# A change to a kernel

A Trainium2 kernel in raw Bass. Each change is traced through the code before it is run; then its result is given, and at the end why.

## The inputs

From the reference program:

~~~python
kernel_name = 'mk_xattn_seq_d2_seqx_r4_65af5c'
~~~

The reference program's inputs, by name, type and shape:

~~~text
x: float32 [4, 1024, 256]
ctx_1024: float32 [4, 154, 256]
L0_xattn_Wq1: float32 [256, 256]
L0_xattn_Wkv1: float32 [256, 512]
L0_xattn_Wo1: float32 [256, 256]
L0_xattn_bo1: float32 [256]
L0_xattn_Wq2: float32 [256, 256]
L0_xattn_Wkv2: float32 [256, 512]
L0_xattn_Wo2: float32 [256, 256]
L0_xattn_bo2: float32 [256]
L0_xattn_Wff1: float32 [256, 2048]
L0_xattn_bff1: float32 [2048]
L0_xattn_Wff2: float32 [1024, 256]
L0_xattn_bff2: float32 [256]
L0_xattn_ln1_s: float32 [256]
L0_xattn_ln1_b: float32 [256]
L0_xattn_ln2_s: float32 [256]
L0_xattn_ln2_b: float32 [256]
L0_xattn_ln3_s: float32 [256]
L0_xattn_ln3_b: float32 [256]
L1_xattn_Wq: float32 [256, 256]
L1_xattn_bq: float32 [256]
L1_xattn_Wk: float32 [256, 256]
L1_xattn_bk: float32 [256]
L1_xattn_Wv: float32 [256, 256]
L1_xattn_bv: float32 [256]
~~~

## The kernel

This version passes the check below. Parts that the changes do not touch are left out, as marked.

~~~python
from contextlib import ExitStack
import concourse.bass as bass
from concourse import mybir
F32 = mybir.dt.float32
BF16 = mybir.dt.bfloat16
F32R = mybir.dt.float32r
ALU = mybir.AluOpType
ACT = mybir.ActivationFunctionType
AX_X = mybir.AxisListType.X
P = 128
B, S, D = 4, 1024, 256
H, DH = 16, 16
KD = D // P
CTX = 154
CT = CTX // 2
NCT = B * 2
CH = 256
TT = CH // P
NCH = B * S // CH
G = 4
W = P // G
VW = DH + 1
HG = H // G
CPB = S // CH
NU = NCH * HG
KT = S // P
SLOTS = HG * KT
PAIRS = G * TT
FF = 4 * D
FM = FF // P
PR2 = 5
# ... lines 32 to 34 left out
PART_AT = ((0, 1, 2), (2, 1, 0))
STACK = ((0, 1, 0), (1, 2, 2))
ROWS = 6 * DH
# ... lines 38 to 51 stand in the diff
def max_tiles(place):
# ... lines 53 to 61 stand in the diff
    ctx = ExitStack()
    with ctx:
# ... lines 64 to 67 left out
        def sem(name):
            return ctx.enter_context(nc.semaphore(name))
# ... lines 70 to 80 left out
        wq1 = sb("wq1", [P, KD, D])
        wkv1 = sb("wkv1", [P, KD, 2 * D])
# ... lines 83 to 94 left out
        bff1 = cols[:, 0:2 * FM]
# ... lines 96 to 110 left out
        pre_x = sb("pre_x", [P, TT, D])
# ... lines 112 to 115 left out
        pre_yT = sb("pre_yT", [P, KD, CH])
        qk_parts = [sb(f"qk_parts{i}", [P, 3, KD * CH], BF16) for i in range(2)]
        qk_f = [sb(f"qk_f{i}", [P, KD * CH]) for i in range(2)]
# ... lines 119 to 130 left out
        q2st_full = sb("q2st", [P, H, CH], BF16)
        q2st = q2st_full[0:ROWS + SHIFT, :, :]
        k2st = sb("k2st", [ROWS + SHIFT, H, CTX], BF16)
# ... lines 134 to 138 left out
        mx2 = sb("mx2", [P, H, TT])
        sh2_hi = sb("sh2_hi", [H * TT, P], BF16)
        sh2_lo = sb("sh2_lo", [H * TT, P], BF16)
        probs2_full = sb("probs2", [P, PR2, 2 * CH])
        probs2 = probs2_full[0:CT, :, :]
# ... lines 144 to 146 left out
        hT = sb("hT", [P, FM, CH])
# ... lines 148 to 179 left out
        ps_max = [ps(f"ps_max{i}", [P, 512]) for i in range(2)]
        ps_s = [ps(f"ps_s{i}", [P, 512]) for i in range(2)]
        ps_o = ps("ps_o", [P, 512])
# ... lines 183 to 191 stand in the diff
        s_const = sem("setup_constants")
# ... lines 193 to 223 left out
        a_T = sem("pre_turned")
        a_y = sem("pre_y")
        a_p = [sem("pre_q"), sem("pre_k")]
        a_f = [sem("pre_q_copied"), sem("pre_k_copied")]
        a_hi = [sem("pre_q_hi"), sem("pre_k_hi")]
        a_rest = [sem("pre_q_rest"), sem("pre_k_rest")]
        a_mid = [sem("pre_q_mid"), sem("pre_k_mid")]
# ... lines 231 to 237 stand in the diff
        g_mt = sem("att_max_tile")
# ... lines 239 to 252 left out
        c_xb = [sem(f"{c}_x_bias") for c in ("mid", "last", "last_end")]
        c_den = [sem(f"{c}_den_loaded") for c in ("mid", "last")]
        c_rd = [sem(f"{c}_inv_den") for c in ("mid", "last")]
        c_inv = [sem(f"{c}_inv_stored") for c in ("mid", "last")]
        c_on = [sem(f"{c}_o_normed") for c in ("mid", "last")]
        c_wo = [sem(f"{c}_wo") for c in ("mid", "last")]
        c_x = [sem(f"{c}_x") for c in ("mid", "last", "last_end")]
        c_st = [sem(f"{c}_stats") for c in ("mid", "last")]
        c_mv = [sem(f"{c}_mean_var") for c in ("mid", "last")]
        c_ve = [sem(f"{c}_var_eps") for c in ("mid", "last")]
        c_rs = [sem(f"{c}_rstd") for c in ("mid", "last")]
        c_xn = [sem(f"{c}_normalised") for c in ("mid", "last")]
        c_T = [sem(f"{c}_turned") for c in ("mid", "last", "last_end")]
        c_y = [sem(f"{c}_y") for c in ("mid", "last", "last_end")]
# ... lines 267 to 269 left out
        c_q2f = sem("mid_q2_copied")
# ... lines 271 to 277 left out
        c_mx = sem("cross_max")
# ... lines 279 to 283 left out
        c_e = sem("cross_exp")
        c_av = sem("cross_pv")
        c_o = sem("cross_o_copied")
# ... lines 287 to 292 left out
        c_h = sem("last_hidden")
# ... lines 294 to 304 left out
        Q2F = 6
        def q2_heads(f):
            h0 = 3 * (f % Q2F)
            return f // Q2F, h0, min(3, H - h0)
# ... lines 309 to 337 stand in the diff
        block = ctx.enter_context(nc.Block())
        @block.sync
        def _(sp):
# ... lines 341 to 348 left out
            at = 0
# ... lines 350 to 369 left out
            def context():
# ... lines 371 to 379 left out
                for i in range(2):
                    span = slice(i * B * CTX // 2, (i + 1) * B * CTX // 2)
                    sp.dma_start(m_s[D:D + 1, span], m_bias[i]).then_inc(s_store, 16)
                sp.wait_ge(s_v2c, NCT)
                sp.dma_start(v2_s.rearrange("(c p) n -> p c n", p=CT), v2_all).then_inc(s_store, 16)
                sp.wait_ge(s_vpb, NCT)
                sp.dma_start(vp_s.rearrange("(c p) n -> p c n", p=CT), vp_all).then_inc(s_store, 16)
                sp.wait_ge(s_store, 9 * 16)
# ... lines 388 to 405 stand in the diff
                yield
            def load_stack(unit):
# ... lines 408 to 414 stand in the diff
                    sp.dma_start(kst[0:3 * DH, heads, :], parts_s[1].rearrange(
                        "(b a j x) k s -> b a k x j s", b=B, a=2, j=G)[b, a, k]).then_inc(g_stack[g], 16)
# ... lines 417 to 449 left out
            def mid(o):
# ... lines 451 to 454 left out
                for i in range(2):
                    sp.wait_ge(g_ost[i], (o + 1) * HG // 2 * 16)
# ... lines 457 to 461 left out
                store_inv(0, rows)
# ... lines 463 to 470 stand in the diff
                yield
            def load_cross(o):
                b = o // (S // CH)
                sp.wait_ge(c_s, o * H)
                sp.wait_ge(c_q2st, (o + 1) * 16)
                q2, k2 = [x.rearrange("x (e k) s -> x e (k s)", k=KD) for x in (q2st, k2st[:, :, :])]
                sp.dma_start(q2[0:3 * DH, :, :], q2_s.rearrange("(o e x) k s -> o x e (k s)", o=NCH, e=H // KD)[o]
                             ).then_inc(c_q2stack, 16)
                sp.dma_start(k2[0:3 * DH, :, :], k2_s.rearrange("(e x) b n -> b x e n", e=H // KD)[b]
                             ).then_inc(c_kv, 16)
                for i in range(3):
                    rows = slice((3 + i) * DH, (4 + i) * DH)
                    sp.dma_start(q2[rows, :, :], q2_s.rearrange(
                        "(o e d t) k s -> o t d e (k s)", o=NCH, e=H // KD, t=3)[o, STACK[0][i]]
                                 ).then_inc(c_q2stack, 16)
                    sp.dma_start(k2[rows, :, :], k2_s.rearrange(
                        "(e d t) b n -> b t d e n", e=H // KD, t=3)[b, STACK[1][i]]).then_inc(c_kv, 16)
# ... lines 488 to 504 stand in the diff
                sp.wait_ge(c_o, o * 4 + 2 * e + 2)
                sp.dma_start(o2_s.rearrange("(o e g p) s -> o e p g s", e=2, g=2, p=P)[o, e],
                             o2_sb[:, e, :].rearrange("p (g s) -> p g s", g=2)).then_inc(c_ost, 16)
            def last(o):
# ... lines 509 to 515 left out
                sp.dma_start(m3[:, :, :], m_s[0:D, :].rearrange("(k p) (b n) -> b p k n", p=P, b=B)[b]).then_inc(c_o2, 16)
                sp.wait_ge(c_av3, o)
                sp.dma_start(vp[:, :, :], vp_s.rearrange("(b a p) n -> b p a n", b=B, p=CT)[b]).then_inc(c_o2, 16)
                yield
                sp.wait_ge(c_rd[1], o + 1)
                store_inv(1, rows)
# ... lines 522 to 529 stand in the diff
                yield
            def store_o(unit):
                sp.wait_ge(g_o, unit + 1)
                sp.dma_start(o1_s[unit * P:(unit + 1) * P, :], o_sb[:, unit % 2, :]).then_inc(g_ost[unit % 2], 16)
# ... lines 534 to 541 stand in the diff
                        heads = slice(unit % HG * G, (unit % HG + 1) * G)
                        for row_, part in ((ROWS, sh_hi), (ROWS + 1, sh_lo)):
                            sp.dma_start(qst[row_:row_ + 1, heads, :].rearrange("a j (q p) -> a (j q) p", p=P),
                                         part[:, :]).then_inc(g_shl, 16)
                def att_work(slot, place):
                    done = first + slot // KT - 1
# ... lines 548 to 562 stand in the diff
                load_values(0, g)
            context()
            run(body, range(MAX_LAG, NIT))
            sp.wait_ge(c_outst, NCH * 16)
        @block.gpsimd
        def _(pool):
# ... lines 569 to 602 left out
            def parts(x, part, at, copied, hi_ready, rest_ready, mid_ready, lo_ready, count):
                hi, mid, lo = [part[:, i, :] for i in at]
                pool.wait_ge(hi_ready, count)
                pool.wait_ge(copied, count)
                nc.gpsimd.tensor_tensor(x[:, :], x[:, :], hi, ALU.subtract).then_inc(rest_ready, 1)
                pool.wait_ge(rest_ready, count)
                nc.gpsimd.tensor_copy(mid, x[:, :]).then_inc(mid_ready, 1)
# ... lines 610 to 660 stand in the diff
        @block.scalar
        def _(act):
            act.wait_ge(s_colT, 1)
            nc.scalar.copy(cols[:, :], ps_o[:, 0:2 * FM + 8 * KD]).then_inc(s_cols, 1)
            act.wait_ge(s_cols, 1)
            act.wait_ge(s_const, 6)
            def context():
# ... lines 668 to 676 left out
                for f in range(4):
                    k, span = f // 2, slice((f % 2) * half, (f % 2 + 1) * half)
# ... lines 679 to 685 left out
                for g in range(2 * KD + 2):
                    k, span = g // 2, slice((g % 2) * half, (g % 2 + 1) * half)
# ... lines 688 to 699 left out
                for i in range(KD * FF1_PIECES):
                    nc.scalar.copy(*ff1_piece(wff1[0], i)).then_inc(s_ffhi, 1)
            def affine(dst, src, layer, done):
                for k in range(KD):
# ... lines 704 to 756 stand in the diff
                        nc.scalar.copy(o2_sb[:, g // 2, (g % 2) * CH:(g % 2 + 1) * CH],
# ... lines 758 to 773 stand in the diff
                                         bias=b_tanh[:, m:m + 1]).then_inc(c_th, 1)
# ... lines 775 to 785 stand in the diff
                    nc.scalar.activation(p3[:, i, :], ps_last[:, i * CH:i * CH + CTX], ACT.Exp,
                                         bias=nm3[:, i:i + 1], accum_out=sum3[:, i:i + 1]).then_inc(c_e3, 1)
# ... lines 788 to 795 stand in the diff
                def exp_tile(step, pair):
# ... lines 797 to 799 left out
                    nc.scalar.activation(probs[:, step % 2, 2 * pair:2 * pair + 2, :].rearrange("p j q -> p (j q)"),
                                         ps_s[pair][:, :], ACT.Exp, scale=SCALE).then_inc(g_e, 1)
# ... lines 802 to 805 left out
                def att_work(slot, place):
# ... lines 807 to 812 left out
                    if slot % KT == 0 and slot and place == SUB - 1:
                        o_copy(step // KT - 1)
# ... lines 815 to 821 stand in the diff
        @block.vector
        def _(dve):
            def context():
                for tile in (kst, k2st):
                    nc.vector.memset(tile[ROWS:ROWS + SHIFT, :, :], 1.0).then_inc(s_ones, 1)
# ... lines 827 to 847 left out
            def normalise(dst, x, mean_var, rstd_, done):
                for i in range(TT):
# ... lines 850 to 863 stand in the diff
            def norm_o(which, sums, invs):
# ... lines 865 to 867 left out
            def residual(which, dst, bank, x, o):
                dve.wait_ge(c_xb[which], o + 1)
                nc.vector.tensor_tensor(dst[:, :, :].rearrange("p i d -> p (i d)"), bank[:, :],
# ... lines 871 to 883 stand in the diff
                residual(0, x1[o % 2], ps_pre, x0, o)
                stats(x1[o % 2], st[0], mv[0], c_st[0], c_mv[0], o * 2)
# ... lines 886 to 914 stand in the diff
                stats(x2, st[1], mv[1], c_st[1], c_mv[1], o * 2)
# ... lines 916 to 923 left out
                for m in range(FM):
                    dve.wait_ge(c_th, o * FM + m + 1)
                    dve.wait_ge(c_gb, o * FM + m + 1)
# ... lines 927 to 940 stand in the diff
                                        AX_X, ALU.max).then_inc(c_mx3, 1)
                dve.wait_ge(c_mx3, o + 1)
                nc.vector.tensor_scalar(nm3[:, :], mx3[:, :], -1.0, None, ALU.mult).then_inc(c_nm3, 1)
                yield
# ... lines 945 to 957 stand in the diff
                dve.wait_ge(hi_done, count)
# ... lines 959 to 966 stand in the diff
                        negative(ps_max[0][0:PAIRS, 0:P], sh_hi, sh_lo, g_shi, g_slo, unit)
                    if not 0 <= unit < NU:
                        return
                    for i in range(max_tiles(place - 1), max_tiles(place)):
                        dve.wait_ge(g_mt, unit * 2 * PAIRS + i + 1)
                        nc.vector.tensor_reduce(mxh[:, i // 2, i % 2:i % 2 + 1], ps_max[i % 2][:, :], AX_X,
                                                ALU.max).then_inc(g_mx, 1)
                    if place == MAX_PAIRED:
# ... lines 975 to 981 stand in the diff
        @block.tensor
        def _(pe):
            mm = nc.tensor.matmul
            pe.wait_ge(s_load, N_FIRST * 16)
            pe.wait_ge(s_const, 2)
            nc.tensor.transpose(ps_o[:, 0:2 * FM + 8 * KD], cols_n, ident[0:2 * FM + 8 * KD, 0:2 * FM + 8 * KD]
                                ).then_inc(s_colT, 1)
# ... lines 989 to 994 stand in the diff
                    for k in range(KD):
                        last = nc.tensor.transpose(ps_w[c % 3][:, k * P:k * P + CT], ctx_n[:, c, k * P:(k + 1) * P],
# ... lines 997 to 1007 left out
                for f in range(4):
                    m, span = f // 2, slice((f % 2) * half, (f % 2 + 1) * half)
# ... lines 1010 to 1044 left out
            def turn(bank, x):
                for k in range(KD):
                    for i in range(TT):
                        last = nc.tensor.transpose(bank[:, k * CH + i * P:k * CH + (i + 1) * P],
                                                   x[:, i, k * P:(k + 1) * P], ident[:, :])
                return last
            def project(bank, w, y):
                for m in range(KD):
                    for k in range(KD):
                        last = mm(bank[:, m * CH:(m + 1) * CH], w[:, k, m * P:(m + 1) * P], y[:, k, :],
                                  start=(k == 0), stop=(k == KD - 1))
                return last
            def project_rows(bank, y, w):
                for i in range(TT):
                    for k in range(KD):
                        last = mm(bank[:, i * D:(i + 1) * D], y[:, k, i * P:(i + 1) * P], w[:, k, :],
# ... lines 1061 to 1143 stand in the diff
                                last = mm(ps_cross[j * W:j * W + VW, 0:CH],
                                          v2[:, a, i * VW:(i + 1) * VW], probs2[:, i % PR2, a * CH:(a + 1) * CH],
                                          start=(a == 0), stop=(a == 1), tile_position=(0, j * W))
# ... lines 1147 to 1173 stand in the diff
                    yield
                pe.wait_ge(c_h, (o + 1) * FM)
                for q in range(4):
                    i = q // 2
                    for m in range((q % 2) * FM // 2, (q % 2 + 1) * FM // 2):
                        last = mm(ps_last[:, i * D:(i + 1) * D], hT[:, m, i * P:(i + 1) * P], wff2[:, m, :],
                                  start=(m == 0), stop=(m == FM - 1))
# ... lines 1181 to 1187 stand in the diff
                pe.wait_ge(c_y[2], o + 1)
                for i in range(TT):
# ... lines 1190 to 1192 left out
# ... lines 1193 to 1199 stand in the diff
                        last = nc.tensor.transpose(ps_last[0:CT, a * CH + i * P:a * CH + (i + 1) * P],
# ... lines 1201 to 1204 left out
                for i in range(TT):
                    for a in range(2):
                        last = mm(ps_last[:, i * D:(i + 1) * D], p3T[:, a, i * P:(i + 1) * P], vp[:, a, :],
# ... lines 1208 to 1218 stand in the diff
                    if not 0 <= unit < NU:
                        return
                    c, g = divmod(unit, HG)
                    for i in range(max_tiles(place - 1), max_tiles(place)):
                        h, q, k = g * G + i // 2 // TT, i // 2 % TT, i % 2
                        if i == 0:
                            pe.wait_ge(g_stack[g], (c + 1 + c // CPB + 1) * 64)
                            pe.wait_ge(g_slo, unit)
                        pe.wait_ge(g_mx, unit * 2 * PAIRS + max(0, i - 1))
                        mm(ps_max[i % 2][:, :], qst[0:ROWS, h, q * P:(q + 1) * P],
                           kst[0:ROWS, h, k * 512:(k + 1) * 512], start=True, stop=True).then_inc(g_mt, 1)
                def scores(step, pair):
                    unit, kt = divmod(step, KT)
# ... lines 1232 to 1251 left out
                def att_work(slot, place):
# ... lines 1253 to 1260 left out
# ... lines 1261 to 1267 stand in the diff
VECTORS = ["L0_xattn_bff1"] + [f"L0_xattn_ln{i + 1}_{c}" for c in "sb" for i in range(3)] + [
# ... lines 1269 to 1291 left out
~~~

## The check

Each version is built for the chip and then run in the instruction-level simulator with its race detector on. The run must end, and the outputs must be finite and agree with the reference within bounds. A version can fail by a data race, a semaphore race, a deadlock, NaN or inf, wrong values, a read of memory that it has not written, or a refusal by the build. The simulator fills memory that was never written with NaN and refuses most reads of bytes that still belong to an earlier tile.

## Change 1, to the kernel above

~~~diff
--- before.py
+++ after.py
@@ -38,14 +38,41 @@
 SHIFT = 2
 MAX_LAG, ATT_LAG, MID_LAG, CROSS_LAG, LAST_LAG = 4, 5, 6, 6, 7
 NIT = NCH + LAST_LAG
-PRE_SLOTS = (-3, -2, -1, 0, 1, 2, 3, 5)
-MID_SLOTS = (0, 2, 3, 4, 5, 6, 7, 8, 9, 10, 11)
-LAST_SLOTS = (0, 2, 4, 6, 7, 8, 9) + tuple(range(10, 18)) + (18, 19, 20, 21, 22, 23, 24, 25, 26, 27, 29)
 SUB = 3
-CROSS_PLACES = (38,) + tuple(42 + 9 * i // 5 for i in range(12)) + (64, 66, 68) + tuple(70 + 5 * i // 4 for i in range(20))
-CROSS_LOAD = 12
-MID_STEPS, CROSS_STEPS, LAST_STEPS = len(MID_SLOTS), len(CROSS_PLACES), len(LAST_SLOTS)
-PV_PLACE, LAST_PLACE = 1, 1
+PLACES = SUB * SLOTS
+def at(slot, place=0):
+    return SUB * slot + place
+PRE = dict(
+    SP=(at(1, 2), at(6), at(8, 2)),
+    DVE=(at(-3, 1), at(-2, 1)),
+    POOL=(at(-3, 2), at(4), at(6, 1)),
+    PE=(at(0, 2), at(2, 2), at(4, 2), at(6, 2)),
+    ACT=(at(1, 1), at(3, 1), at(5, 1), at(7, 1)))
+MID = dict(
+    SP=(at(0, 1), at(2, 2), at(3, 1), at(11)),
+    DVE=(at(2, 1), at(4, 1), at(5, 2), at(6, 2)),
+    POOL=(at(1, 1), at(6, 1), at(9, 1)),
+    PE=(at(5), at(7, 1), at(8, 1)),
+    ACT=(at(8), at(9)))
+FF1_AT, FF2_AT, CROSS_AT = at(10), at(19, 1), at(23)
+MAX_AT = (at(13, 2), at(14, 2), at(15, 2), at(16, 2), at(17, 2)) + tuple(at(18, 1) + i for i in range(7))
+SCORE_AT = tuple(CROSS_AT + 3 * i // 2 for i in range(H))
+LAST = dict(
+    SP=(at(0, 2), at(2, 2), at(3, 2), at(29)),
+    DVE=(at(2, 2), at(5), at(7), at(7, 2), at(9, 1)) + tuple(FF1_AT + SUB * m + 4 for m in range(FM)) + (
+        FF2_AT + 10, FF2_AT + 15, FF2_AT + 21, FF2_AT + 26),
+    POOL=(at(0, 2), at(7, 1), at(9)),
+    PE=(at(6), at(8)) + tuple(FF1_AT + SUB * m for m in range(FM)) + tuple(FF2_AT + i * 5 // 2 for i in range(4)) + (
+        FF2_AT + 11, FF2_AT + 14, FF2_AT + 20, FF2_AT + 23),
+    ACT=(at(8, 2),) + tuple(FF1_AT + SUB * m + 3 for m in range(FM)) + (FF2_AT + 12, FF2_AT + 18, FF2_AT + 21))
+CROSS = dict(
+    SP=(at(11, 1), at(21, 2), SCORE_AT[7] + 6, PLACES),
+    DVE=MAX_AT + (at(21),),
+    POOL=(),
+    PE=MAX_AT + (at(20, 2),) + tuple(
+        x for h in range(H) for x in (SCORE_AT[h],) + (SCORE_AT[h] + 2,) * (h % G == G - 1)),
+    ACT=tuple(x for h in range(H) for x in (SCORE_AT[h] + 1,) + (SCORE_AT[h] + 3,) * (h % G == G - 1)))
+PV_PLACE = 1
 LEAD = 2
 MAX_TURN, MAX_FIRST, MAX_LAST, MAX_PAIRED = 0, 1, 21, 22
 O_STORE, UNIT_LOAD = 0, 2
@@ -53,9 +80,9 @@
     if place < MAX_FIRST:
         return 0
     return min(2 * PAIRS, -(-(place + 1 - MAX_FIRST) * 2 * PAIRS // (MAX_LAST + 1 - MAX_FIRST)))
-def max_unit(n, at):
-    unit = HG * (n - ATT_LAG) + at // (SUB * KT) + LEAD
-    return unit, at % (SUB * KT)
+def max_unit(n, now):
+    unit = HG * (n - ATT_LAG) + now // (SUB * KT) + LEAD
+    return unit, now % (SUB * KT)
 def alone(n):
     return n >= NCH + ATT_LAG
 def xattn_kernel(nc, t, out):
@@ -183,9 +210,15 @@
         ps_last = ps("ps_last", [P, 512])
         ps_cross = ps("ps_cross", [P, 512])
         ps_pre = ps("ps_pre", [P, 512])
-        cross_max_banks = ([ps_cross, ps_pre], ps_s)
-        cross_banks = ([ps_cross, ps_cross], ps_s)
-        last_banks = ([ps_last, ps_last], [ps_last, ps_max[0]])
+        def max_bank(f, spare):
+            if spare:
+                return ps_s[f % 2]
+            return ps_cross if f < 5 or f % 2 == 0 else ps_pre
+        def max_before(f, spare):
+            return next((e for e in reversed(range(f)) if max_bank(e, spare) is max_bank(f, spare)), -1) + 1
+        def score_bank(h, spare):
+            return ps_s[h % 2] if spare else ps_pre
+        ff1_banks = [ps_last, ps_pre]
         ps_w = [ps_last, ps_cross, ps_max[0]]
         s_load = sem("setup_pre_loaded")
         s_load2 = sem("setup_rest_loaded")
@@ -231,7 +264,7 @@
         a_lo = [sem("pre_q_lo"), sem("pre_k_lo")]
         a_v = sem("pre_v")
         a_vc = sem("pre_v_copied")
-        a_qkst = sem("pre_parts_stored")
+        a_qkst = [sem("pre_q_stored"), sem("pre_k_stored")]
         a_vst = sem("pre_v_stored")
         g_stack = [sem(f"att_stacks_loaded{i}") for i in range(HG)]
         g_v = [sem(f"att_values_loaded{i}") for i in range(HG)]
@@ -309,29 +342,25 @@
         def run(body, iterations):
             for n in iterations:
                 body(n, ATT_LAG <= n < NCH + ATT_LAG)
-        def walk(n, chains, pre, mid, cross, last, att_work, max_work, tail, loads=lambda slot: None,
-                 late_last=False):
-            def advance(kind, make, lag, table, at, span):
-                for first in (n, n + 1):
-                    for _ in range(table.count(at - span * (first - n))):
+        def walk(engine, n, chains, pre, mid, cross, last, att_work, max_work, tail, loads=lambda slot: None):
+            def advance(name, places, make, lag, now):
+                for first in (n - 1, n, n + 1):
+                    for _ in range(places[engine].count(now - PLACES * (first - n))):
                         index = first - lag
                         if 0 <= index < NCH:
-                            if (kind, index) not in chains:
-                                chains[kind, index] = make(index)
-                            next(chains[kind, index])
+                            if (name, index) not in chains:
+                                chains[name, index] = make(index)
+                            next(chains[name, index])
             for slot in range(SLOTS):
                 for place in range(SUB):
-                    max_work(SUB * slot + place)
+                    now = at(slot, place)
+                    max_work(now)
                     att_work(slot, place)
-                    if place == LAST_PLACE and not late_last:
-                        advance("last", last, LAST_LAG, LAST_SLOTS, slot, SLOTS)
-                    if place == SUB - 1:
-                        advance("pre", pre, 0, PRE_SLOTS, slot, SLOTS)
-                        advance("mid", mid, MID_LAG, MID_SLOTS, slot, SLOTS)
-                        if late_last:
-                            advance("last", last, LAST_LAG, LAST_SLOTS, slot, SLOTS)
-                        loads(slot)
-                    advance("cross", cross, CROSS_LAG, CROSS_PLACES, SUB * slot + place, SUB * SLOTS)
+                    advance("pre", PRE, pre, 0, now)
+                    advance("mid", MID, mid, MID_LAG, now)
+                    advance("last", LAST, last, LAST_LAG, now)
+                    advance("cross", CROSS, cross, CROSS_LAG, now)
+                loads(slot)
             tail()
             if n == NIT - 1:
                 assert all(next(work, None) is None for work in chains.values())
@@ -388,18 +417,18 @@
                 for k in range(KD):
                     sp.dma_start(ff1_raw[k], t["L0_xattn_Wff1"][k * P:(k + 1) * P, :]).then_inc(s_ff, 16)
             def pre(p):
-                for _ in range(4):
-                    yield
                 sp.wait_ge(a_T, p + 1)
                 if p + 1 < NCH:
                     load_x(p + 1)
-                for _ in range(3):
-                    yield
+                yield
                 b, c = p // (S // CH), p % (S // CH)
                 for kind in range(2):
                     sp.wait_ge(a_lo[kind], p + 1)
                     sp.dma_start(parts_s[kind].rearrange("(b p t) k (c s) -> b c p (t k) s", b=B, p=P, s=CH)[b, c],
-                                 qk_parts[kind][:, :, :].rearrange("p t (k s) -> p (t k) s", k=KD)).then_inc(a_qkst, 16)
+                                 qk_parts[kind][:, :, :].rearrange("p t (k s) -> p (t k) s", k=KD)
+                                 ).then_inc(a_qkst[kind], 16)
+                    if kind == 0:
+                        yield
                 sp.wait_ge(a_vc, p + 1)
                 sp.dma_start(v_s.rearrange("(c i p) n -> c p i n", i=TT, p=P)[p],
                              v_sb[:, :, :, :].rearrange("p i h w -> p i (h w)")).then_inc(a_vst, 16)
@@ -408,7 +437,8 @@
                 c, g = divmod(unit, HG)
                 b, k, a = c // CPB, g // 2, g % 2
                 heads = slice(g * G, (g + 1) * G)
-                sp.wait_ge(a_qkst, (b + 1) * CPB * 32)
+                for kind in range(2):
+                    sp.wait_ge(a_qkst[kind], (b + 1) * CPB * 16)
                 if c:
                     sp.wait_ge(g_s, (unit - HG + 1) * 2 * KT)
                 if c % CPB == 0:
@@ -463,8 +493,7 @@
                 yield
                 sp.wait_ge(c_inv[0], (o + 1) * 16)
                 load_inv(den, rows, c_in)
-                for _ in range(MID_STEPS - 3):
-                    yield
+                yield
                 sp.wait_ge(c_q2lo, o + 1)
                 sp.dma_start(q2_s.rearrange("(o p t) k s -> o p (t k s)", p=P, t=3)[o],
                              q2_parts[:, :, :].rearrange("p t n -> p (t n)")).then_inc(c_q2st, 16)
@@ -488,17 +517,15 @@
                 sp.wait_ge(c_av, o * 4)
                 sp.dma_start(v2[:, :, :], v2_s.rearrange("(b a p) n -> b p a n", b=B, p=CT)[b]).then_inc(c_kv, 16)
             def cross(o):
-                for _ in range(14):
-                    yield
+                load_cross(o)
+                yield
                 sp.wait_ge(c_slo, o + 1)
                 for row_, part in ((ROWS, sh2_hi), (ROWS + 1, sh2_lo)):
                     sp.dma_start(q2st[row_:row_ + 1, :, :].rearrange("a h (i p) -> a (h i) p", i=TT),
                                  part[:, :]).then_inc(c_shl, 16)
-                for _ in range(11):
-                    yield
+                yield
                 store_o2(o, 0)
-                for _ in range(10):
-                    yield
+                yield
                 store_o2(o, 1)
                 yield
             def store_o2(o, e):
@@ -522,8 +549,7 @@
                 yield
                 sp.wait_ge(c_inv[1], (o + 1) * 16)
                 load_inv(den2, rows, c_o2)
-                for _ in range(LAST_STEPS - 3):
-                    yield
+                yield
                 sp.wait_ge(c_out, (o + 1) * 2)
                 sp.dma_start(out.rearrange("b s d -> (b s) d").rearrange(
                     "(c i p) d -> c p i d", i=TT, p=P)[o], xb[:, :, :]).then_inc(c_outst, 16)
@@ -534,8 +560,8 @@
             chains = {}
             def body(n, has_att):
                 first = HG * (n - ATT_LAG)
-                def max_work(at):
-                    unit, place = max_unit(n, at)
+                def max_work(now):
+                    unit, place = max_unit(n, now)
                     if place == MAX_TURN and 0 < unit <= NU:
                         unit -= 1
                         sp.wait_ge(g_slo, unit + 1)
@@ -548,15 +574,13 @@
                     if slot % KT == O_STORE and place == 0 and 0 <= done < NU:
                         store_o(done)
                 def loads(slot):
-                    g, at = divmod(slot, KT)
+                    g, k = divmod(slot, KT)
                     done = first + g - 1
-                    if at == UNIT_LOAD and 0 <= done and done + HG < NU:
+                    if k == UNIT_LOAD and 0 <= done and done + HG < NU:
                         load_stack(done + HG)
                         if (done // HG + 1) % CPB == 0:
                             load_values((done // HG + 1) // CPB, done % HG)
-                    if slot == CROSS_LOAD and 0 <= n - CROSS_LAG < NCH:
-                        load_cross(n - CROSS_LAG)
-                walk(n, chains, pre, mid, cross, last, att_work, max_work, lambda: None, loads)
+                walk("SP", n, chains, pre, mid, cross, last, att_work, max_work, lambda: None, loads)
             run(body, range(-1, MAX_LAG))
             for g in range(HG):
                 load_stack(g)
@@ -610,51 +634,39 @@
                 pool.wait_ge(mid_ready, count)
                 nc.gpsimd.tensor_tensor(lo, x[:, :], mid, ALU.subtract).then_inc(lo_ready, 1)
             def pre(p):
-                yield
                 rstd(pre_mv, pre_ve, pre_rs, a_mv, a_ve, a_rs, p + 1)
-                for _ in range(3):
-                    yield
-                pool.wait_ge(a_qkst, p * 32)
+                yield
                 for i in range(2):
+                    pool.wait_ge(a_qkst[i], p * 16)
                     parts(qk_f[i], qk_parts[i], PART_AT[i], a_f[i], a_hi[i], a_rest[i], a_mid[i], a_lo[i], p + 1)
-                    yield
-                for _ in range(2):
                     yield
             def add_bias(dst, x, bias, done):
                 for i in range(TT):
                     last = nc.gpsimd.tensor_tensor(dst[:, i, :], x[:, i, :], bias[:, :], ALU.add)
                 last.then_inc(done, 1)
             def mid(o):
-                yield
                 pool.wait_ge(c_x0, (o + 1) * 16)
                 add_bias(x0, x0, bo1, c_xb[0])
-                for _ in range(4):
-                    yield
+                yield
                 rstd(mv[0], ve[0], rs[0], c_mv[0], c_ve[0], c_rs[0], o + 1)
-                for _ in range(4):
-                    yield
+                yield
                 pool.wait_ge(c_q2st, o * 16)
                 parts(q2_f, q2_parts, PART_AT[0], c_q2f, c_q2hi, c_q2rest, c_q2mid, c_q2lo, o + 1)
                 yield
-                yield
             def cross(o):
-                for _ in range(CROSS_STEPS):
-                    yield
+                yield
             def last(o):
                 pool.wait_ge(c_outst, o * 16)
                 add_bias(xb, x1[o % 2], bo2, c_xb[1])
-                for _ in range(4):
-                    yield
+                yield
                 rstd(mv[1], ve[1], rs[1], c_mv[1], c_ve[1], c_rs[1], o + 1)
                 yield
                 pool.wait_ge(c_x[1], o + 1)
                 add_bias(xb, x2, bff2, c_xb[2])
-                for _ in range(LAST_STEPS - 5):
-                    yield
+                yield
             chains = {}
             def body(n, has_att):
-                walk(n, chains, pre, mid, cross, last, lambda slot, place: None, lambda at: None, lambda: None,
-                     late_last=True)
+                walk("POOL", n, chains, pre, mid, cross, last, lambda slot, place: None, lambda now: None, lambda: None)
             run(body, range(-1, MAX_LAG))
             context()
             run(body, range(MAX_LAG, NIT))
@@ -704,53 +716,44 @@
                     nc.scalar.activation(dst[:, k, :], src[:, k * CH:(k + 1) * CH], ACT.Identity,
                                          scale=ln_s[:, layer, k:k + 1], bias=ln_b[:, layer, k:k + 1]).then_inc(done, 1)
             def pre(p):
-                for _ in range(3):
-                    yield
                 act.wait_ge(a_T, p + 1)
-                affine(pre_yT, ps_pre, 0, a_y)
+                affine(pre_yT, ps_cross, 0, a_y)
                 yield
                 for i in range(2):
                     act.wait_ge(a_p[i], p + 1)
                     act.wait_ge(a_lo[i], p)
-                    act.wait_ge(a_qkst, p * 32)
+                    act.wait_ge(a_qkst[i], p * 16)
                     if i == 0:
                         act.wait_ge(c_q2st, max(0, p - MID_LAG) * 16)
-                    nc.scalar.copy(qk_parts[i][:, PART_AT[i][0], :], ps_pre[:, :]).then_inc(a_hi[i], 1)
-                    nc.scalar.copy(qk_f[i][:, :], ps_pre[:, :]).then_inc(a_f[i], 1)
+                    nc.scalar.copy(qk_parts[i][:, PART_AT[i][0], :], ps_cross[:, :]).then_inc(a_hi[i], 1)
+                    nc.scalar.copy(qk_f[i][:, :], ps_cross[:, :]).then_inc(a_f[i], 1)
                     yield
                 act.wait_ge(a_vst, p * 16)
                 act.wait_ge(a_v, p + 1)
                 nc.scalar.copy(v_sb[:, :, :, 0:DH].rearrange("p i h d -> p (i h) d"),
-                               ps_pre[:, :].rearrange("p (n d) -> p n d", d=DH)).then_inc(a_vc, 1)
-                yield
+                               ps_cross[:, :].rearrange("p (n d) -> p n d", d=DH)).then_inc(a_vc, 1)
                 yield
             def mid(o):
-                for _ in range(7):
-                    yield
                 act.wait_ge(c_T[0], o + 1)
                 affine(oT, ps_pre, 1, c_y[0])
                 yield
                 act.wait_ge(c_q2, o + 1)
                 act.wait_ge(c_q2lo, o)
                 act.wait_ge(c_q2st, o * 16)
-                act.wait_ge(a_qkst, min(NCH, o + MID_LAG + 1) * 32)
+                act.wait_ge(a_qkst[0], min(NCH, o + MID_LAG + 1) * 16)
                 nc.scalar.copy(q2_parts[:, PART_AT[0][0], :], ps_pre[:, :]).then_inc(c_q2hi, 1)
                 nc.scalar.copy(q2_f[:, :], ps_pre[:, :]).then_inc(c_q2f, 1)
                 yield
-                yield
-                yield
             def cross(o):
                 spare = alone(o + CROSS_LAG)
-                for _ in range(16):
-                    yield
                 for h in range(H):
                     act.wait_ge(c_s, o * H + h + 1)
                     act.wait_ge(c_av, o * 4 + max(0, (h - PR2) // G + 1))
-                    nc.scalar.activation(probs2[:, h % PR2, :], cross_banks[spare][h % 2][0:CT, :], ACT.Exp,
+                    nc.scalar.activation(probs2[:, h % PR2, :], score_bank(h, spare)[0:CT, :], ACT.Exp,
                                          scale=SCALE).then_inc(c_e, 1)
                     yield
-                    if h % G == 0 and h or h == H - 1:
-                        g = max(0, h - 1) // G
+                    if h % G == G - 1:
+                        g = h // G
                         if g == 0:
                             act.wait_ge(c_ost, o * 32)
                         act.wait_ge(c_av, o * 4 + g + 1)
@@ -758,16 +761,13 @@
                                        ps_cross[:, 0:CH]).then_inc(c_o, 1)
                         yield
             def last(o):
-                spare = alone(o + LAST_LAG)
-                for _ in range(6):
-                    yield
                 act.wait_ge(c_T[1], o + 1)
                 affine(den2, ps_last, 2, c_y[1])
                 act.wait_ge(c_y[1], (o + 1) * 2)
                 nc.scalar.copy(y3[0][:, :, :], den2[:, :, :]).then_inc(c_y3hi, 1)
                 yield
                 for m in range(FM):
-                    bank = last_banks[spare][m % 2]
+                    bank = ff1_banks[m % 2]
                     act.wait_ge(c_f1, o * FM + m + 1)
                     act.wait_ge(c_h, o * FM + max(0, m - 1))
                     nc.scalar.activation(th[:, m % 2, :], bank[:, CH:2 * CH], ACT.Tanh, scale=GELU_A / 2,
@@ -775,11 +775,8 @@
                     nc.scalar.activation(gb[:, m % 2, :], bank[:, CH:2 * CH], ACT.Identity, scale=0.5,
                                          bias=b_half[:, m:m + 1]).then_inc(c_gb, 1)
                     yield
-                for _ in range(5):
-                    yield
                 act.wait_ge(c_T[2], o + 1)
                 nc.scalar.copy(den2[:, :, :].rearrange("p k s -> p (k s)"), ps_last[:, :]).then_inc(c_y[2], 1)
-                yield
                 yield
                 act.wait_ge(c_nm3, o + 1)
                 for i in range(TT):
@@ -788,8 +785,6 @@
                 yield
                 act.wait_ge(c_pT, o + 1)
                 nc.scalar.copy(p3T[:, :, :].rearrange("p a s -> p (a s)"), ps_last[0:CT, :]).then_inc(c_pTc, 1)
-                yield
-                yield
                 yield
             chains = {}
             def body(n, has_att):
@@ -815,7 +810,7 @@
                 def tail():
                     if has_att:
                         o_copy(HG * (n - ATT_LAG + 1) - 1)
-                walk(n, chains, pre, mid, cross, last, att_work, lambda at: None, tail)
+                walk("ACT", n, chains, pre, mid, cross, last, att_work, lambda now: None, tail)
             run(body, range(-1, MAX_LAG))
             context()
             run(body, range(MAX_LAG, NIT))
@@ -850,14 +845,12 @@
                     nc.vector.tensor_scalar(dst[:, i, :], x[:, i, :], mean_var[:, i, 0:1], rstd_[:, i:i + 1],
                                             ALU.subtract, ALU.mult).then_inc(done, 1)
             def pre(p):
-                yield
                 dve.wait_ge(a_x, (p + 1) * 16)
                 stats(pre_x, pre_st, pre_mv, a_st, a_mv, p * 2)
                 yield
                 dve.wait_ge(a_rs, p + 1)
                 normalise(pre_x, pre_x, pre_mv, pre_rs, a_xn)
-                for _ in range(6):
-                    yield
+                yield
             def invert(which, o):
                 dve.wait_ge(c_den[which], (o + 1) * 16)
                 nc.vector.reciprocal(den_c[which][:, :], den_c[which][:, :]).then_inc(c_rd[which], 1)
@@ -871,13 +864,10 @@
                                         x[:, :, :].rearrange("p i d -> p (i d)"), ALU.add).then_inc(c_x[which], 1)
                 dve.wait_ge(c_x[which], o + 1)
             def mid(o):
-                yield
                 invert(0, o)
-                yield
                 yield
                 dve.wait_ge(c_in, (o + 1) * 64)
                 norm_o(0, oT, den)
-                yield
                 yield
                 dve.wait_ge(c_wo[0], o + 1)
                 dve.wait_ge(c_xb[1], max(0, o - 1))
@@ -886,29 +876,23 @@
                 yield
                 dve.wait_ge(c_rs[0], o + 1)
                 normalise(den_rows, x1[o % 2], mv[0], rs[0], c_xn[0])
-                for _ in range(5):
-                    yield
+                yield
             def cross(o):
                 spare = alone(o + CROSS_LAG)
-                yield
                 for f in range(2 * Q2F):
                     i, h0, nh = q2_heads(f)
                     dve.wait_ge(c_mt, o * 2 * Q2F + f + 1)
-                    nc.vector.tensor_reduce(mx2[:, h0:h0 + nh, i], cross_max_banks[spare][f % 2][:, 0:nh * CTX].rearrange(
+                    nc.vector.tensor_reduce(mx2[:, h0:h0 + nh, i], max_bank(f, spare)[:, 0:nh * CTX].rearrange(
                         "p (h n) -> p h n", h=nh), AX_X, ALU.max).then_inc(c_mx, 1)
                     yield
                 dve.wait_ge(c_mT, o + 1)
                 negative(ps_cross[0:H * TT, 0:P], sh2_hi, sh2_lo, c_shi, c_slo, o + 1)
-                for _ in range(CROSS_STEPS - 13):
-                    yield
+                yield
             def last(o):
-                spare = alone(o + LAST_LAG)
-                yield
                 invert(1, o)
                 yield
                 dve.wait_ge(c_o2, (o + 1) * 112)
                 norm_o(1, oT2, den2)
-                yield
                 yield
                 dve.wait_ge(c_wo[1], o + 1)
                 residual(1, x2, ps_last, xb, o)
@@ -927,14 +911,11 @@
                     nc.vector.scalar_tensor_tensor(th[:, m % 2, :], th[:, m % 2, :], 1.0, gb[:, m % 2, :],
                                                    ALU.add, ALU.mult).then_inc(c_gt, 1)
                     dve.wait_ge(c_gt, o * FM + m + 1)
-                    nc.vector.scalar_tensor_tensor(hT[:, m, :], last_banks[spare][m % 2][:, 0:CH], bff1[:, m:m + 1],
+                    nc.vector.scalar_tensor_tensor(hT[:, m, :], ff1_banks[m % 2][:, 0:CH], bff1[:, m:m + 1],
                                                    th[:, m % 2, :], ALU.add, ALU.mult).then_inc(c_h, 1)
-                    yield
-                for _ in range(4):
                     yield
                 dve.wait_ge(c_f2, o + 1)
                 residual(2, x2, ps_last, xb, o)
-                yield
                 yield
                 dve.wait_ge(c_s3, o + 1)
                 nc.vector.tensor_reduce(mx3[:, :], ps_last[:, :].rearrange("p (i n) -> p i n", i=TT)[:, :, 0:CTX],
@@ -945,13 +926,11 @@
                 dve.wait_ge(c_e3, (o + 1) * TT)
                 nc.vector.reciprocal(inv3[:, :], sum3[:, :]).then_inc(c_inv3, 1)
                 yield
-                yield
                 dve.wait_ge(c_inv3, o + 1)
                 dve.wait_ge(c_av3, o + 1)
                 for i in range(TT):
                     nc.vector.scalar_tensor_tensor(xb[:, i, :], ps_last[:, i * D:(i + 1) * D], inv3[:, i:i + 1],
                                                    x2[:, i, :], ALU.mult, ALU.add).then_inc(c_out, 1)
-                yield
                 yield
             def negative(src, hi, lo, hi_done, lo_done, count):
                 nc.vector.tensor_scalar(hi[:, :], src, -1.0, None, ALU.mult).then_inc(hi_done, 1)
@@ -959,8 +938,8 @@
                 nc.vector.scalar_tensor_tensor(lo[:, :], src, -1.0, hi[:, :], ALU.mult, ALU.subtract).then_inc(lo_done, 1)
             chains = {}
             def body(n, has_att):
-                def max_work(at):
-                    unit, place = max_unit(n, at)
+                def max_work(now):
+                    unit, place = max_unit(n, now)
                     if place == MAX_TURN and 0 < unit <= NU:
                         dve.wait_ge(g_mT, unit)
                         dve.wait_ge(g_shl, (unit - 1) * 32)
@@ -975,7 +954,7 @@
                         dve.wait_ge(g_mx, (unit + 1) * 2 * PAIRS)
                         dve.wait_ge(g_mT, unit)
                         nc.vector.tensor_reduce(mxq[:, :], mxh[:, :, :], AX_X, ALU.max).then_inc(g_mp, 1)
-                walk(n, chains, pre, mid, cross, last, lambda slot, place: None, max_work, lambda: None, late_last=True)
+                walk("DVE", n, chains, pre, mid, cross, last, lambda slot, place: None, max_work, lambda: None)
             run(body, range(-1, MAX_LAG))
             context()
             run(body, range(MAX_LAG, NIT))
@@ -989,6 +968,7 @@
             pe.wait_ge(s_const, 6)
             def context():
                 pe.wait_ge(s_load2, N_REST * 16)
+                pe.wait_ge(a_vc, MAX_LAG)
                 for c in range(NCT):
                     if c >= 3:
                         pe.wait_ge(s_ctT, c - 2)
@@ -1061,83 +1041,70 @@
                                   start=(k == 0), stop=(k == KD - 1))
                 return last
             def pre(p):
-                for _ in range(3):
-                    yield
                 pe.wait_ge(a_vc, p)
-                pe.wait_ge(c_q2f, max(0, p - MID_LAG))
-                pe.wait_ge(c_mx, max(0, p - CROSS_LAG) * 2 * Q2F)
+                pe.wait_ge(c_o, max(0, p - CROSS_LAG) * 4)
                 pe.wait_ge(a_xn, (p + 1) * 2)
-                turn(ps_pre, pre_x).then_inc(a_T, 1)
+                turn(ps_cross, pre_x).then_inc(a_T, 1)
                 yield
                 pe.wait_ge(a_y, (p + 1) * 2)
-                project(ps_pre, wq1, pre_yT).then_inc(a_p[0], 1)
+                project(ps_cross, wq1, pre_yT).then_inc(a_p[0], 1)
                 yield
                 pe.wait_ge(a_f[0], p + 1)
-                project(ps_pre, wkv1, pre_yT).then_inc(a_p[1], 1)
+                project(ps_cross, wkv1, pre_yT).then_inc(a_p[1], 1)
                 yield
                 pe.wait_ge(a_f[1], p + 1)
-                project_rows(ps_pre, pre_yT, wkv1[:, :, D:2 * D]).then_inc(a_v, 1)
-                yield
+                project_rows(ps_cross, pre_yT, wkv1[:, :, D:2 * D]).then_inc(a_v, 1)
                 yield
             def mid(o):
-                for _ in range(4):
-                    yield
-                pe.wait_ge(a_vc, min(NCH, o + MID_LAG + 1))
-                pe.wait_ge(c_mx, o * 2 * Q2F)
-                pe.wait_ge(c_q2f, o)
+                pe.wait_ge(c_e, o * H)
+                pe.wait_ge(c_h, max(0, o - 1) * FM)
                 pe.wait_ge(c_on[0], o + 1)
                 project_rows(ps_pre, oT, wo1).then_inc(c_wo[0], 1)
                 yield
-                yield
-                yield
                 pe.wait_ge(c_xn[0], (o + 1) * 2)
                 turn(ps_pre, den_rows).then_inc(c_T[0], 1)
                 yield
                 pe.wait_ge(c_y[0], (o + 1) * 2)
                 project(ps_pre, wq2, oT).then_inc(c_q2, 1)
                 yield
-                yield
-                yield
             def cross(o):
                 spare = alone(o + CROSS_LAG)
-                yield
                 pe.wait_ge(s_fflo, KD * FF1_PIECES)
                 for f in range(2 * Q2F):
                     if f == 0:
                         pe.wait_ge(c_q2stack, (o + 1) * 64)
                         pe.wait_ge(c_kv, (o + 1) * 80)
+                        pe.wait_ge(a_vc, min(NCH, o + CROSS_LAG + 1))
                         pe.wait_ge(c_o, o * 4)
-                    else:
-                        pe.wait_ge(c_mx, o * 2 * Q2F + f - 1)
+                    elif max_before(f, spare):
+                        pe.wait_ge(c_mx, o * 2 * Q2F + max_before(f, spare))
+                    elif not spare:
+                        pe.wait_ge(c_h, o * FM)
                     i, h0, nh = q2_heads(f)
                     for j in range(nh):
-                        last = mm(cross_max_banks[spare][f % 2][:, j * CTX:(j + 1) * CTX], q2st[0:ROWS, h0 + j, i * P:(i + 1) * P],
+                        last = mm(max_bank(f, spare)[:, j * CTX:(j + 1) * CTX], q2st[0:ROWS, h0 + j, i * P:(i + 1) * P],
                                   k2st[0:ROWS, h0 + j, :], start=True, stop=True)
                     last.then_inc(c_mt, 1)
                     yield
                 pe.wait_ge(c_mx, (o + 1) * 2 * Q2F)
                 nc.tensor.transpose(ps_cross[0:H * TT, 0:P], mx2[:, :, :].rearrange("p h i -> p (h i)"),
                                     ident[:, :]).then_inc(c_mT, 1)
-                for _ in range(3):
-                    yield
+                yield
                 for h in range(H):
                     if h == 0:
                         pe.wait_ge(c_shl, (o + 1) * 32)
-                    elif h % G == 1 and h > 1 and not spare:
-                        pe.wait_ge(c_o, o * 4 + h // G)
                     else:
                         pe.wait_ge(c_e, o * H + h - spare)
-                    at = h % (H // KD) * KD + h // (H // KD)
+                    at_ = h % (H // KD) * KD + h // (H // KD)
                     for a in range(2):
-                        last = mm(cross_banks[spare][h % 2][0:CT, a * CH:(a + 1) * CH], k2st[:, at, a * CT:(a + 1) * CT],
-                                  q2st[:, at, :], start=True, stop=True)
+                        last = mm(score_bank(h, spare)[0:CT, a * CH:(a + 1) * CH], k2st[:, at_, a * CT:(a + 1) * CT],
+                                  q2st[:, at_, :], start=True, stop=True)
                     last.then_inc(c_s, 1)
                     yield
-                    if h % G == 0 and h or h == H - 1:
-                        g = max(0, h - 1) // G
+                    if h % G == G - 1:
+                        g = h // G
                         pe.wait_ge(c_e, o * H + h + 1)
-                        if spare:
-                            pe.wait_ge(c_o, o * 4 + g)
+                        pe.wait_ge(c_o, o * 4 + g)
                         for a in range(2):
                             for j in range(G):
                                 i = G * g + j
@@ -1147,27 +1114,24 @@
                         last.then_inc(c_av, 1)
                         yield
             def last(o):
-                spare = alone(o + LAST_LAG)
-                for _ in range(3):
-                    yield
                 pe.wait_ge(c_on[1], o + 1)
                 pe.wait_ge(c_out, o * 2)
                 project_rows(ps_last, oT2, wo2).then_inc(c_wo[1], 1)
                 yield
-                yield
-                yield
                 pe.wait_ge(c_xn[1], (o + 1) * 2)
                 turn(ps_last, oT2_rows).then_inc(c_T[1], 1)
                 yield
                 pe.wait_ge(c_y3lo, o + 1)
                 for m in range(FM):
-                    if m > spare:
-                        pe.wait_ge(c_h, o * FM + m - spare)
+                    if m == 1:
+                        pe.wait_ge(c_q2f, min(NCH, o + LAST_LAG - MID_LAG + 1))
+                    elif m > 1:
+                        pe.wait_ge(c_h, o * FM + m - 1)
                     for part in range(2):
                         cols_ = slice((part * FM + m) * P, (part * FM + m + 1) * P)
                         terms = [(k, w, y) for k in range(KD) for w, y in ((0, 0), (0, 1), (1, 0))]
                         for i, (k, w, y) in enumerate(terms):
-                            last = mm(last_banks[spare][m % 2][:, part * CH:(part + 1) * CH],
+                            last = mm(ff1_banks[m % 2][:, part * CH:(part + 1) * CH],
                                       wff1[w][:, k, cols_], y3[y][:, k, :],
                                       start=(i == 0), stop=(i == len(terms) - 1))
                     last.then_inc(c_f1, 1)
@@ -1181,7 +1145,6 @@
                     if q == 3:
                         last.then_inc(c_f2, 1)
                     yield
-                yield
                 pe.wait_ge(c_x[2], o + 1)
                 turn(ps_last, x2).then_inc(c_T[2], 1)
                 yield
@@ -1193,7 +1156,6 @@
                     last = mm(ps_last[:, i * CH:i * CH + CTX], ones[:, :], m3_b[:, :], start=False, stop=True)
                 last.then_inc(c_s3, 1)
                 yield
-                yield
                 pe.wait_ge(c_e3, (o + 1) * TT)
                 for a in range(2):
                     for i in range(TT):
@@ -1208,11 +1170,10 @@
                                   start=(a == 0), stop=(a == 1))
                 last.then_inc(c_av3, 1)
                 yield
-                yield
             chains = {}
             def body(n, has_att):
-                def max_work(at):
-                    unit, place = max_unit(n, at)
+                def max_work(now):
+                    unit, place = max_unit(n, now)
                     if place == MAX_TURN and 0 < unit <= NU:
                         pe.wait_ge(g_mp, unit)
                         nc.tensor.transpose(ps_max[0][0:PAIRS, 0:P], mxq[:, :], ident[:, :]).then_inc(g_mT, 1)
@@ -1261,7 +1222,7 @@
                 def tail():
                     if has_att:
                         values(SLOTS * (n - ATT_LAG + 1) - 1)
-                walk(n, chains, pre, mid, cross, last, att_work, max_work, tail)
+                walk("PE", n, chains, pre, mid, cross, last, att_work, max_work, tail)
             run(body, range(-1, MAX_LAG))
             context()
             run(body, range(MAX_LAG, NIT))
~~~

### Trace

1. Hunks, in order.
   - Constants: slot tables become per-engine place tables; a module function `at` appears.
   - `max_unit`: a rename only.
   - Banks: `max_bank`, `max_before`, `score_bank` and `ff1_banks` are new. `a_qkst` becomes two semaphores.
   - `walk`: takes an engine name and looks at `first in (n - 1, n, n + 1)`.
   - SP: idle yields go, q and k stores use separate semaphores, and `load_cross` becomes the first cross step.
   - POOL: idle yields go; each q/k store is waited for separately.
   - ACT: pre reads `ps_cross`; scores come from `score_bank`; the o copy follows h = 3, 7, 11, 15.
   - DVE: maxima come from `max_bank`, FF1 results from `ff1_banks`.
   - PE: context waits `a_vc`; pre moves to `ps_cross`; waits in mid, cross and last are rewritten.

2. Does each generator have as many steps as its table? `PLACES` is 96, FM 8, H 16.
   - PRE: SP 3, DVE 2, POOL 3, PE 4, ACT 4, each equal to its visible yields.
   - MID: POOL 3, PE 3, ACT 2 and DVE 4 agree. SP has 4 places; the old count of 11 = 8 + two visible + one hidden fixes one hidden yield, so now 1 + 3 = 4.
   - LAST: SP 4, POOL 3, ACT 1+8+3 = 12. PE has 18: two, eight, four, then T2, s3, pT, av3. DVE has 17: the old 26 fixes three hidden yields, giving 2+3+8+4.
   - CROSS: SP 4, DVE 13, PE 12+1+16+4 = 33, ACT 20; POOL is never advanced.

   All agree, so no StopIteration arises.

3. Do places past an iteration's end, or the name `at`, go wrong? SP cross has place 96, reached at now 0 with `first = n - 1`. For index 15, first is 21 and n is 22 = NIT-1, so it is emitted. Negative DVE places -8 and -5 become 88 and 91 of the previous iteration. SP's `at = 0` is local to its block function, while `walk` calls the module function. PE's own variable became `at_`. These close.

4. `ps_cross`, pre against cross. In iteration p, pre(p) runs on PE at places 2, 8, 14, 20. It waits `c_o >= (p-6)*4`, so crosses through p-7 have been copied out. For p = 7 that is 4, cross(0). It also waits `a_vc >= p`, the previous pre.
   Then cross(o), n = o+6, writes first at place 41 after `a_vc >= min(16, o+7)`, which covers pre(o+6). Inside pre, `a_y`, `a_f[0]` and `a_f[1]` separate each overwrite from the ACT reads. Closed in steady state.

5. Maxima. f = 0..4 use `ps_cross`, and 5, 7, 9, 11 use `ps_pre`; 6, 8, 10 return to `ps_cross`. `max_before` gives 1, 2, 3, 4 for f = 1..4, 0 for f = 5, 5 for f = 6, 6 for f = 7 and 10 for f = 11. Each is the reduction that read that bank last.
   What protects f = 5? `pe.wait_ge(c_h, o * FM)` covers last(o-1), the FF1 of the same iteration. mid(o) is already over: `c_q2stack` follows the `c_q2lo` wait on SP, and POOL's lo follows both ACT reads. Closed.
   The transpose waits for all 12 maxima. `c_shl` for h = 0 follows `c_slo`, so DVE has finished both banks.

6. Scores and values. Ordinary scores share `ps_pre`; h waits `c_e >= o*16+h`, so the one previous Exp is done. PV for g = 0 follows h = 3 and waits `c_e >= o*16+4` and `c_o >= o*4`; g = 1 waits for copy 0.
   Does the `probs2` ring of 5 hold? h = 5 reuses entry 0 after `c_av >= o*4+1`; h = 9 reuses entry 4 after 2. Both values were consumed. For o = 15, n = 21 is `alone` and scores alternate over `ps_s`, waiting h-1. Closed.

7. `ps_pre` among mid, FF1 and scores. mid(o) waits `c_e >= o*16` (cross o-1) and `c_h >= (o-1)*8` (last o-2, the previous iteration). FF1 m = 1 of last(o) waits `c_q2f >= min(16, o+2)`, hence mid(o+1), which itself waited for cross(o). For o = 15 no new mid exists, and cross(15) used `ps_s`, so 16 suffices. m = 2 waits `c_h` 1, m = 7 waits 6, matching two banks.
   ACT's q2hi read precedes its q2f read on one engine; the Trainium skill's VectorE and TensorE pages call ScalarE's queue strict FIFO. The link for later scores is `c_q2lo`. For FF1 the order leans on q2f completing after q2hi.

8. Split `a_qkst`. One increment of 16 per p goes to each entry. ACT and POOL wait `p*16`; `load_stack` waits both at `(b+1)*CPB*16` = 64 for b = 0. mid waits only entry 0; `q2_parts` pairs with `qk_parts[0]`, as pre's `if i == 0` wait on `c_q2st` shows. SP waited `a_lo[0]` before that store, so `qk_f[0]` is finished too. The declarations of `q2_parts` and `q2_f` are left out.

9. Is there a cycle in the new order?
   - mid: DVE 7, SP 8 and 10, DVE 13, PE 15, DVE 17, POOL 19, DVE 20, PE 22, ACT 24, PE 25, ACT 27, POOL 28, SP 33; `load_cross` follows at 34.
   - last: SP 2, DVE 8, SP 8 and 11, DVE 15, PE 18, DVE 21, POOL 22, DVE 23, PE 24, ACT 26, DVE 28, PE 30; FF1 m is PE 30+3m, ACT +3, DVE +4.
   - tail: PE 58..65, DVE 68, PE 69, ACT 70, PE 72, DVE 73, ACT 76, PE 78, ACT 79, PE 81, DVE 84, SP 87.
   - cross: PE mT 62, DVE 63, SP 65, PE 69.

   Each producer precedes its consumer.
   Can score h = 1 at PE place 70 wait for ACT's Exp 0 at the same place? Before Exp 0, ACT's place 70 calls `att_work` and then takes its tail step, which needs PE 69; both precede cross in `walk`. The bodies of those calls are partly left out; nothing printed makes ACT need a later PE step.

10. Context boundary. `ps_w` contains `ps_cross`, which pre now uses. On entry, `pe.wait_ge(a_vc, MAX_LAG)` needs 4; pre(0..3) are emitted in n = -1..3, so it is met and the bank is free. On exit, pre(4) turns into `ps_cross` at place 2 of n = 4, waiting `a_vc >= 4`, `c_o >= 0` and `a_xn >= 10`. DVE gives that `a_xn` in n = 3, before its context. Does PE's context end with the last read of `ps_cross` waited for? The deciding lines are left out, so this stays open. Later users are safe: cross waits `c_kv`.

11. Operands: the pre and score accesses stay in one 512-column fp32 bank; two column halves of 256 and three CTX columns (462) fit. No new SBUF is allocated.

12. Weighing: step counts, bank handovers and emission order close on printed lines. The riskiest new access is pre on `ps_cross`, closed in steady state by `pe.wait_ge(c_o, max(0, p - CROSS_LAG) * 4)` and the `a_vc` wait in cross; only the exit from context is unproved. Were it to fail, an unordered PSUM access there would come first. The forecast is a pass.

Verdict before the run: it passes the check (chance of passing: 68 in 100).

### Result

The version passed the check.

## Why change 1 passed

A near version deadlocked:

~~~text
DeadlockException: Deadlock detected!
simulate(): machine quiescent with 47 timeline(s) still parked — deadlock:
  core 0 I-12524: parked on SemWait { wait: SyncWait { sync_type: semaphore, id: 219, ant_name: Some("cross_max_tile"), wait_mode: sem_ge_imm, wait_value: Some(182), wait_reg: None }, receive_overhead_ns: 7 }
  core 0 I-1870: parked on SemWait { wait: SyncWait { sync_type: semaphore, id: 223, ant_name: Some("cross_shift_lo"), wait_mode: sem_ge_imm, wait_value: Some(16), wait_reg: None }, receive_overhead_ns: 0 }
[cut]
~~~

From that version to this one:

~~~diff
--- before.py
+++ after.py
@@ -1079,6 +1079,6 @@
                     elif max_before(f, spare):
                         pe.wait_ge(c_mx, o * 2 * Q2F + max_before(f, spare))
-                    else:
-                        pe.wait_ge(c_h, max(0, o - 1 + 1) * FM)
+                    elif not spare:
+                        pe.wait_ge(c_h, o * FM)
                     i, h0, nh = q2_heads(f)
                     for j in range(nh):
~~~

The easiest place to break is a wait on PE for `c_h` that depends on PE's own later matmuls. The rule comes from the code: PE emits its waits and matmuls in one stream.

In an ordinary cross, only f = 5 has `max_before` 0 after f = 0. It sits at place 55, and FF1 of last(o-1) ends on PE at 51, so `pe.wait_ge(c_h, o * FM)` can be met. For o = 15, `spare` puts f = 0 and f = 1 in different `ps_s` banks, so f = 1 also has 0.

The near version then waits `c_h` >= 120 at place 44, where last(14) has emitted only m = 0..4 (places 30..42). Value 120 needs m = 5..7, behind that wait. The message fits: `cross_max_tile` parked at 182 = 15*12+2, the f = 1 reduction, and `cross_shift_lo` at 16, SP's shift store.

`elif not spare:` drops that wait, because these maxima do not touch `ps_pre`. `ps_s` is likely free by then: mid(15) waits for all attention stores through `g_ost`, and f = 0 waits `c_q2stack` after it.

On a chip. No chip run of this version is shown, and a pass in the simulator leaves that open.

The trace in hindsight. Step 9 decided it, with step 5 for the banks. One attribution in step 7 is false: the VectorE page does not call ScalarE's queue strict FIFO; the TensorE and PSUM pages do. But the spare branch of the maxima went untested: step 5 lists `max_before` only for the ordinary banks, and step 9 does not look at f = 1 at o = 15, exactly where the near version waits for `c_h` and hung. Step 6 treats o = 15 for scores only. Step 10 rested on left-out lines for the exit from context; the pass settles that doubt for the checker. Step 9 also leaned on partly left-out attention bodies, and step 8 on buffers whose declarations are left out.

To carry over. When a bank-dependent wait is computed per tile, evaluate it for the spare banks too, and check that whatever the waiting engine itself must do for each needed increment is emitted before the wait.
